# A change to a kernel

A Trainium2 kernel in Tile for eight cores. Each change is traced through the code before it is run; then its result is given, and at the end why.

## The inputs

From the reference program:

~~~python
kernel_name = 'mk_flamingo_gated_d1_seqx_r8_fe298c'
~~~

The reference program's inputs, by name, type and shape, before any split over the cores:

~~~text
x: bfloat16 [32, 56, 256]
ctx_2048: bfloat16 [32, 1500, 256]
g_xattn: bfloat16 [1]
g_ffn: bfloat16 [1]
L0_xattn_Wq: bfloat16 [256, 256]
L0_xattn_Wk: bfloat16 [256, 256]
L0_xattn_Wv: bfloat16 [256, 256]
L0_ffn_W_gate: bfloat16 [16, 256]
L0_ffn_W_qkv: bfloat16 [768, 256]
~~~

## The kernel

This version passes the check below.

~~~python
import concourse.bass as bass
import concourse.tile as tile
from concourse import mybir
BF = mybir.dt.bfloat16
F32 = mybir.dt.float32
U32 = mybir.dt.uint32
ACTF = mybir.ActivationFunctionType
ALU = mybir.AluOpType
AX = mybir.AxisListType
ENG = mybir.EngineType
NB = 4
NT = 56
D = 256
CT = 125
NCH = 12
NC = NB * NCH
GROUPS = [(0, 2), (2, 2), (4, 4), (8, 4)] + [(12 + 4 * i, 4) for i in range(9)]
NG = len(GROUPS)
LOC = {}
for _g, (_a, _n) in enumerate(GROUPS):
    for _k in range(_n):
        LOC[_a + _k] = (_g, _k)
SC8 = 8 ** -0.5
GS = 18
def input_shard_spec():
    ax = ("core_a", "core_b", "hbm")
    return {"x": (ax, None, None), "ctx_2048": (ax, None, None)}
def kernel(tc, ins, outs):
    with tc.manual_schedule(engines={ENG.PE, ENG.Activation, ENG.DVE, ENG.Pool}):
        body(tc, ins, outs)
def body(tc, ins, outs):
    nc = tc.nc
    x, ctx = ins["x"], ins["ctx_2048"]
    out = outs[0]
    Wq, Wk, Wv = ins["L0_xattn_Wq"], ins["L0_xattn_Wk"], ins["L0_xattn_Wv"]
    Wg, Wqkv = ins["L0_ffn_W_gate"], ins["L0_ffn_W_qkv"]
    with (
        tc.sbuf_pool(name="const", bufs=1) as cp,
        tc.sbuf_pool(name="work", bufs=2) as wp,
        tc.psum_pool(name="ps_s", bufs=3) as psS,
        tc.psum_pool(name="ps_x", bufs=1) as psX,
        tc.psum_pool(name="ps_y", bufs=1) as psY,
    ):
        nc.scalar.preload_act_table_set("natural_log_exp_and_others")
        ident = cp.tile([128, 128], BF, name="ident")
        nc.gpsimd.memset(ident[:], 1.0)
        nc.gpsimd.affine_select(out=ident[:], in_=ident[:], pattern=[[-1, 128]], compare_op=ALU.is_equal,
                                fill=0.0, base=0, channel_multiplier=1)
        ctx_sb = [cp.tile([CT, NCH, D], BF, name=f"ctx{b}") for b in range(NB)]
        xx = cp.tile([128, 2, D], BF, name="xx")
        xt = [xx[:, p] for p in range(2)]
        wcat = cp.tile([128, 2, 2, D], BF, name="wcat")
        wq_n = cp.tile([128, 2, D], BF, name="wq_n")
        wqkv_n = cp.tile([128, 6, D], BF, name="wqkv_n")
        wg_n = cp.tile([16, D], BF, name="wg_n")
        gx = cp.tile([128, 2], BF, name="gx")
        nc.vector.memset(xx[:], 0.0)
        warm = cp.tile([128, 512], BF, name="warm")
        nc.vector.memset(warm[:], 0.0)
        ctx_v = [ctx[b].rearrange("(p j) d -> p j d", j=NCH) for b in range(NB)]
        x_v = x[:].rearrange("(p b) n d -> b n p d", b=2)
        nc.sync.dma_start(out=ctx_sb[0][:, 0:2, :], in_=ctx_v[0][:, 0:2, :])
        nc.scalar.dma_start(out=xx[0:NT], in_=x_v[0])
        nc.scalar.dma_start(out=xx[64:64 + NT], in_=x_v[1])
        nc.sync.dma_start(out=wcat[:, 0], in_=Wk[:].rearrange("(i two) c -> i two c", two=2))
        nc.sync.dma_start(out=wcat[:, 1], in_=Wv[:].rearrange("(i two) c -> i two c", two=2))
        nc.scalar.dma_start(out=wq_n[:], in_=Wq[:].rearrange("(h i) c -> i h c", i=128))
        nc.sync.dma_start(out=ctx_sb[0][:, 2:4, :], in_=ctx_v[0][:, 2:4, :])
        nc.sync.dma_start(out=ctx_sb[0][:, 4:8, :], in_=ctx_v[0][:, 4:8, :])
        nc.sync.dma_start(out=ctx_sb[0][:, 8:, :], in_=ctx_v[0][:, 8:, :])
        nc.sync.dma_start(out=gx[:, 0:1], in_=ins["g_xattn"][:].unsqueeze(0).to_broadcast([128, 1]))
        nc.sync.dma_start(out=gx[:, 1:2], in_=ins["g_ffn"][:].unsqueeze(0).to_broadcast([128, 1]))
        for b in range(1, NB):
            nc.sync.dma_start(out=ctx_sb[b][:], in_=ctx_v[b])
        nc.sync.dma_start(out=wqkv_n[:], in_=Wqkv[:].rearrange("(h i) c -> i h c", i=128))
        nc.sync.dma_start(out=wg_n[:], in_=Wg[:])
        eps6 = cp.tile([128, 1], F32, name="eps6")
        nc.vector.memset(eps6[:], 1e-6)
        eps5 = cp.tile([128, 1], F32, name="eps5")
        nc.vector.memset(eps5[:], 1e-5)
        bm4 = cp.tile([128, 2, 2], BF, name="bm4")
        bm16 = cp.tile([128, 8], BF, name="bm16")
        with nc.allow_low_precision(reason="exact 0/1 masks"):
            nc.vector.tensor_reduce(bm4[:], ident[:].rearrange("p (j g d i) -> p g i j d", j=4, g=2, i=2), AX.XY, ALU.add)
            nc.vector.tensor_reduce(bm16[:], ident[:].rearrange("p (a d) -> p a d", a=8), AX.X, ALU.add)
        kT = [cp.tile([128, 2, n, 128], BF, name=f"kT{g}") for g, (_, n) in enumerate(GROUPS)]
        kv = [cp.tile([CT, n, 32, GS], BF, name=f"kv{g}") for g, (_, n) in enumerate(GROUPS)]
        for g in range(NG):
            nc.vector.memset(kv[g][:, :, 16:32, 16:17], 1.0)
        NP = 5
        P = [cp.tile([128, 32, 64], BF, name=f"P{i}") for i in range(NP)]
        for t in P:
            nc.gpsimd.memset(t[:, :, NT:64], 0.0)
        for g in range(NG):
            nc.gpsimd.memset(kT[g][:, :, :, CT:128], 0.0)
        qbd = [cp.tile([128, 2, 4, NT], BF, name=f"qbd{b}") for b in range(NB)]
        att = [cp.tile([128, 32, 8], F32, name=f"att{p}") for p in range(2)]
        for p in range(2):
            nc.gpsimd.memset(att[p][:], 0.0)
        acc = [cp.tile([128, 16, 17], F32, name=f"acc{b}") for b in range(NB)]
        def X(shape, dt, nm):
            return psX.tile(shape, dt, name=nm, tag="x")
        def Y(shape, dt, nm):
            return psY.tile(shape, dt, name=nm, tag="y")
        wps = Y([128, 512], F32, "warm")
        for _ in range(6):
            nc.tensor.matmul(wps[:], ident[:], warm[:], start=True, stop=True)
        wkvT = cp.tile([128, 4, 2, 128], BF, name="wkvT")
        wqT = cp.tile([128, 2, 2, 128], BF, name="wqT")
        def prep(srcs, dst, permute, alloc, eng):
            ps = alloc([128, 2, 2, 128], BF, "wt")
            for h in range(2):
                for c in range(2):
                    nc.tensor.transpose(ps[:, h, c], srcs[h][:, 128 * c:128 * c + 128], ident[:])
            if permute:
                eng(dst.rearrange("p h c (g d i) -> p (h c g) d i", d=8, i=2),
                    ps[:].rearrange("p h c (g i d) -> p (h c g) d i", i=2, d=8))
            else:
                eng(dst, ps[:])
        def rsqrt_(dst, src, scale, epst, n, tag):
            t = wp.tile([128, n], F32, name="rs" + tag)
            p = src.shape[0]
            nc.scalar.activation(t[0:p], src, ACTF.Ln, bias=epst[0:p], scale=scale)
            nc.scalar.activation(dst, t[0:p], ACTF.Exp, scale=-0.5)
        def qpath(p, alloc, evac):
            st = wp.tile([128, 6], F32, name="stq")
            mv = wp.tile([128, 2], F32, name="mvq")
            nc.vector.bn_stats(st[:], xt[p])
            nc.vector.bn_aggr(mv[:], st[:])
            yield
            rstd = wp.tile([128, 1], F32, name="rstdq")
            rsqrt_(rstd[:], mv[:, 1:2], 1.0, eps5, 1, "lnq")
            if p == 1:
                yield
            h = wp.tile([128, D], BF, name="hq")
            nc.vector.tensor_scalar(h[:], xt[p], mv[:, 0:1], rstd[:], ALU.subtract, ALU.mult)
            yield
            ps = alloc([128, 2, 128], BF, "hT")
            for c in range(2):
                nc.tensor.transpose(ps[:, c, :], h[:, 128 * c:128 * c + 128], ident[:])
            hT = wp.tile([128, 2, 128], BF, name="hTq")
            evac(hT[:], ps[:])
            yield
            ps = alloc([128, 2, 8, 8, 2], F32, "qps")
            for c in range(2):
                nc.tensor.matmul(ps[:], hT[:, c, :], wqT[:, :, c], start=(c == 0), stop=(c == 1))
            q = wp.tile([128, 16, 8, 2], F32, name="q_f", bufs=1)
            sq = wp.tile([128, 16, 8, 2], F32, name="q_sq", bufs=1)
            pq = ps[:].rearrange("p h g d i -> p (h g) d i")
            if p == 0:
                nc.scalar.activation(sq[:], pq, ACTF.Square)
                nc.vector.tensor_copy(q[:], pq)
            else:
                nc.vector.tensor_copy(q[:], pq)
                nc.gpsimd.tensor_tensor(sq[:], q[:], q[:], ALU.mult)
                yield
            ss = wp.tile([128, 16, 2], F32, name="q_ss")
            nc.vector.tensor_reduce(ss[:], sq[:].rearrange("p g d i -> p g i d"), AX.X, ALU.add)
            yield
            r = wp.tile([128, 16, 2], F32, name="q_r")
            rsqrt_(r[:].rearrange("p g i -> p (g i)"), ss[:].rearrange("p g i -> p (g i)"), 0.125, eps6, 32, "q")
            yield
            qh = wp.tile([128, 16, 8, 2], BF, name="q_h")
            (nc.vector if p == 0 else nc.gpsimd).tensor_tensor(
                qh[:], q[:], r[:].unsqueeze(2).to_broadcast([128, 16, 8, 2]), ALU.mult)
            yield
            pt = alloc([128, 2, 128], BF, "qT")
            qf = qh[:].rearrange("p g d i -> p (g d i)")
            for c in range(2):
                nc.tensor.transpose(pt[:, c, :], qf[:, 128 * c:128 * c + 128], ident[:])
            qT = wp.tile([128, 2, 128], BF, name="qT_sb")
            evac(qT[:], pt[:])
            for b2 in range(2):
                b = 2 * p + b2
                for c in range(2):
                    eng = nc.vector if (b, c) == (0, 0) else nc.gpsimd
                    eng.tensor_tensor(
                        qbd[b][:, c], qT[:, c, 64 * b2:64 * b2 + NT].unsqueeze(1).to_broadcast([128, 4, NT]),
                        bm4[:].rearrange("p g i -> p (g i)").unsqueeze(2).to_broadcast([128, 4, NT]), ALU.mult)
                if b == 0:
                    yield
            yield
        cTs, rss, kns = {}, {}, {}
        def st_T(G, alloc=None, evac=None):
            c0, n = GROUPS[G]
            b, k0 = c0 // NCH, c0 % NCH
            ps = (alloc or Y)([128, 2, n, 128], BF, "cT")
            for k in range(n):
                for c in range(2):
                    nc.tensor.transpose(ps[:, c, k, 0:CT], ctx_sb[b][:, k0 + k, 128 * c:128 * c + 128],
                                        ident[0:CT, 0:CT])
            cTs[G] = wp.tile([128, 2, n, CT], BF, name="cT_sb", bufs=3)
            (evac or nc.vector.tensor_copy)(cTs[G][:], ps[:, :, :, 0:CT])
            rss[G] = wp.tile([CT, n, 16, 2], F32, name="kss", bufs=3)
        def st_KV(u, alloc=None, mode="pool"):
            G, k = LOC[u]
            cT = cTs[G]
            ps = (alloc or X)([128, 32, 16], F32, "kvp")
            for c in range(2):
                nc.tensor.matmul(ps[0:CT], cT[:, c, k], wkvT[:, :, c], start=(c == 0), stop=(c == 1))
            kk = kv[G][:, k, 0:16, 0:16]
            sq = wp.tile([CT, 16, 8, 2], F32, name="ksq", bufs=2)
            if mode == "act":
                nc.scalar.activation(sq[:].rearrange("p g d i -> p g (d i)"), ps[0:CT, 0:16], ACTF.Square)
                nc.vector.tensor_copy(kk, ps[0:CT, 0:16])
                nc.vector.tensor_reduce(rss[G][:, k], sq[:].rearrange("p g d i -> p g i d"), AX.X, ALU.add)
                return lambda: nc.scalar.copy(kv[G][:, k, 16:32, 0:16], ps[0:CT, 16:32])
            if mode == "evac":
                nc.scalar.copy(kv[G][:, k, :, 0:16], ps[0:CT])
            else:
                nc.vector.tensor_copy(kv[G][:, k, :, 0:16], ps[0:CT])
            nc.gpsimd.tensor_tensor(sq[:].rearrange("p g d i -> p g (d i)"), kk, kk, ALU.mult)
            if mode == "last":
                return lambda: nc.vector.tensor_reduce(rss[G][:, k], sq[:].rearrange("p g d i -> p g i d"),
                                                       AX.X, ALU.add)
            t1 = wp.tile([CT, 16, 4, 2], F32, name="kt1", bufs=2)
            nc.gpsimd.tensor_tensor(t1[:], sq[:, :, 0:4], sq[:, :, 4:8], ALU.add)
            t2 = wp.tile([CT, 16, 2, 2], F32, name="kt2", bufs=2)
            nc.gpsimd.tensor_tensor(t2[:], t1[:, :, 0:2], t1[:, :, 2:4], ALU.add)
            nc.gpsimd.tensor_tensor(rss[G][:, k], t2[:, :, 0], t2[:, :, 1], ALU.add)
        rts = {}
        lns = {}
        def st_LN(G):
            n = GROUPS[G][1]
            lns[G] = wp.tile([CT, n * 32], F32, name="rsk")
            nc.scalar.activation(lns[G][:], rss[G][:].rearrange("p k g i -> p (k g i)"), ACTF.Ln, bias=eps6[0:CT],
                                 scale=0.125)
        def st_EX(G):
            rts[G] = wp.tile([CT, GROUPS[G][1], 16, 2], BF, name="kr_r", bufs=3)
            nc.scalar.activation(rts[G][:].rearrange("p k g i -> p (k g i)"), lns[G][:], ACTF.Exp, scale=-0.5)
        def st_LE(G):
            st_LN(G)
            st_EX(G)
        def st_mul(G):
            n = GROUPS[G][1]
            kn = wp.tile([CT, n, 16, 8, 2], BF, name="kn", bufs=2)
            kns[G] = kn
            for k in range(n):
                nc.vector.tensor_tensor(
                    kn[:, k], kv[G][:, k, 0:16, 0:16].rearrange("p g (d i) -> p g d i", i=2),
                    rts[G][:, k].unsqueeze(2).to_broadcast([CT, 16, 8, 2]), ALU.mult)
        def st_kT(G, alloc=None, evac=None):
            c0, n = GROUPS[G]
            ps = (alloc or Y)([128, 2, n, 128], BF, "kTp")
            for k in range(n):
                kf = kns[G][:, k].rearrange("p g d i -> p (g d i)")
                for h in range(2):
                    nc.tensor.transpose(ps[:, h, k, 0:CT], kf[:, 128 * h:128 * h + 128], ident[0:CT, 0:CT])
            (evac or nc.vector.tensor_copy)(kT[G][:, :, :, 0:CT], ps[:, :, :, 0:CT])
        pairs = {}
        def st_S(c):
            b = c // NCH
            pr = [psS.tile([128, 2, 512], F32, name="s", tag="s") for _ in range(2)]
            pairs[c] = pr
            for h in range(2):
                for j in range(4):
                    sl = slice(32 * j, 32 * j + 32)
                    nc.tensor.matmul(pr[j // 2][:, j % 2, 224 * h:224 * h + 224], kT[LOC[c][0]][sl, h, LOC[c][1]],
                                     qbd[b][sl, h].rearrange("p a n -> p (a n)"), start=(h == 0), stop=True,
                                     skip_group_check=True)
        def st_E(c, t):
            Pt = P[c % NP]
            nc.scalar.activation(
                Pt[:, 16 * t:16 * t + 16, 0:NT].rearrange("p (j s) n -> p j s n", j=2),
                pairs[c][t][:, :, 0:448].rearrange("p j (s n) -> p j s n", n=NT), ACTF.Exp, scale=SC8)
        def st_PV(c, n=2):
            b = c // NCH
            ps = Y([128, 16, 17], F32, "pv")
            first = True
            for cc in range(c, c + n):
                Pt = P[cc % NP]
                for j in range(4):
                    for h in range(2):
                        for g2 in range(2):
                            sidx = (j * 2 + h) * 2 + g2
                            gp = 8 * h + 2 * j + g2
                            nc.tensor.matmul(ps[:, gp], Pt[0:CT, 2 * sidx:2 * sidx + 2].rearrange("p a n -> p (a n)"),
                                             kv[LOC[cc][0]][:, LOC[cc][1], 16 + gp, 0:17], start=first,
                                             stop=(cc == c + n - 1),
                                             skip_group_check=True)
                            first = False
            if c % NCH == 0:
                nc.vector.tensor_copy(acc[b][:], ps[:])
            else:
                nc.vector.tensor_tensor(acc[b][:], ps[:], acc[b][:], ALU.add)
        def finish(b):
            p, b2 = b // 2, b % 2
            rec = wp.tile([128, 16], F32, name="rec")
            nc.vector.reciprocal(rec[:], acc[b][:, :, 16])
            av = att[p][:].rearrange("p (g two) d -> p g two d", two=2)
            for o in range(2):
                nc.vector.tensor_tensor(
                    av[64 * b2:64 * b2 + NT, :, o, :], acc[b][64 * o:64 * o + NT, :, 8 * o:8 * o + 8],
                    rec[64 * o:64 * o + NT].unsqueeze(2).to_broadcast([NT, 16, 8]), ALU.mult)
        tg = cp.tile([128, 2], F32, name="tg")
        cmask = cp.tile([128, 8, NT], BF, name="cmask")
        iota16 = cp.tile([128, 16], F32, name="iota16")
        ebuf = cp.tile([128, 16, 64], BF, name="ebuf")
        vbd = [cp.tile([128, 2, 17], BF, name=f"vbd{b2}") for b2 in range(2)]
        w2T = cp.tile([128, 2, 6, 128], BF, name="w2T")
        wgT = cp.tile([128, 2, 16], BF, name="wgT")
        def gates():
            gs = cp.tile([128, 2], F32, name="gs")
            nc.gpsimd.tensor_scalar(gs[:], gx[:], 0.0, 2.0, ALU.is_ge, ALU.mult)
            nc.gpsimd.tensor_scalar(gs[:], gs[:], -1.0, None, ALU.add)
            ga = cp.tile([128, 2], F32, name="ga")
            nc.gpsimd.tensor_tensor(ga[:], gx[:], gs[:], ALU.mult)
            yield
            ge = cp.tile([128, 2], F32, name="ge")
            nc.scalar.activation(ge[:], ga[:], ACTF.Exp, scale=-2.0)
            gl = cp.tile([128, 2], F32, name="gl")
            nc.scalar.activation(gl[:], ge[:], ACTF.Ln, bias=1.0)
            gd = cp.tile([128, 2], F32, name="gd")
            nc.scalar.activation(gd[:], gl[:], ACTF.Exp, scale=-1.0)
            yield
            gn = cp.tile([128, 2], F32, name="gn")
            nc.gpsimd.tensor_scalar(gn[:], ge[:], -1.0, 1.0, ALU.mult, ALU.add)
            nc.gpsimd.tensor_tensor(gn[:], gn[:], gs[:], ALU.mult)
            nc.gpsimd.tensor_tensor(tg[:], gn[:], gd[:], ALU.mult)
            yield
        def ffn_memsets():
            nc.gpsimd.memset(cmask[:], 0.0)
            for b2 in range(2):
                sl = slice(64 * b2, 64 * b2 + 64)
                nc.gpsimd.affine_select(out=cmask[sl], in_=cmask[sl], pattern=[[0, 8], [-1, NT]],
                                        compare_op=ALU.is_ge, fill=-1e30, base=0, channel_multiplier=1)
            nc.gpsimd.iota(iota16[:], pattern=[[1, 16]], base=0, channel_multiplier=0,
                           allow_small_or_imprecise_dtypes=True)
            nc.gpsimd.memset(ebuf[:], 0.0)
            for b2 in range(2):
                nc.gpsimd.memset(vbd[b2][:], 0.0)
                for o in range(2):
                    nc.gpsimd.memset(vbd[b2][64 * o:64 * o + 64, o, 16:17], 1.0)
        def prep_ffn(k0):
            ps = X([128, 2, 3, 128], BF, "wt")
            for ch in range(2):
                for k in range(3):
                    nc.tensor.transpose(ps[:, ch, k], wqkv_n[:, k0 + k, 128 * ch:128 * ch + 128], ident[:])
            nc.vector.tensor_copy(w2T[:, :, k0:k0 + 3], ps[:])
            if k0 == 0:
                ps = Y([128, 2, 16], BF, "wt")
                for ch in range(2):
                    nc.tensor.transpose(ps[:, ch], wg_n[:, 128 * ch:128 * ch + 128], ident[0:16, 0:16])
                nc.vector.tensor_copy(wgT[:], ps[:])
        def ffn(p, res):
            x1 = wp.tile([128, D], F32, name="x1")
            nc.vector.scalar_tensor_tensor(x1[:], att[p][:].rearrange("p h d -> p (h d)"), tg[:, 0:1], xt[p],
                                           ALU.mult, ALU.add)
            st = wp.tile([128, 6], F32, name="stf")
            mv = wp.tile([128, 2], F32, name="mvf")
            nc.vector.bn_stats(st[:], x1[:])
            nc.vector.bn_aggr(mv[:], st[:])
            yield
            rstd = wp.tile([128, 1], F32, name="rstdf")
            rsqrt_(rstd[:], mv[:, 1:2], 1.0, eps5, 1, "lnf")
            yield
            hb = wp.tile([128, D], BF, name="hf")
            nc.vector.tensor_scalar(hb[:], x1[:], mv[:, 0:1], rstd[:], ALU.subtract, ALU.mult)
            yield
            ps = X([128, 2, 128], BF, "hT")
            for c in range(2):
                nc.tensor.transpose(ps[:, c, :], hb[:, 128 * c:128 * c + 128], ident[:])
            hT = wp.tile([128, 2, 128], BF, name="hTf")
            nc.vector.tensor_copy(hT[:], ps[:])
            yield
            pg = Y([128, 2, 256], F32, "pg")
            for c in range(2):
                nc.tensor.matmul(pg[:, 1, 0:16], hT[:, c], wgT[:, c], start=(c == 0), stop=(c == 1))
            for h in range(2):
                for c in range(2):
                    nc.tensor.matmul(pg[:, 0, 128 * h:128 * h + 128], w2T[:, c, h], hT[:, c],
                                     start=(c == 0), stop=(c == 1))
            pkv = X([128, 2, 16, 16], F32, "pkv")
            for c in range(2):
                nc.tensor.matmul(pkv[:], hT[:, c], w2T[:, c, 2:6], start=(c == 0), stop=(c == 1))
            lg = wp.tile([128, 16], F32, name="lg")
            nc.vector.tensor_copy(lg[:], pg[:, 1, 0:16])
            mx = wp.tile([128, 8], F32, name="mx")
            nc.vector.max(mx[:], lg[:])
            mi = wp.tile([128, 8], U32, name="mi")
            nc.vector.max_index(mi[:], mx[:], lg[:])
            nmx = wp.tile([128, 1], F32, name="nmx")
            nc.vector.tensor_scalar(nmx[:], mx[:, 0:1], -1.0, None, ALU.mult)
            mif = wp.tile([128, 1], F32, name="mif")
            nc.vector.tensor_copy(mif[:], mi[:, 0:1])
            qTf = wp.tile([128, 2, 128], BF, name="qTf")
            if p == 0:
                nc.vector.tensor_copy(qTf[:].rearrange("p a b -> p (a b)"), pg[:, 0])
            else:
                nc.scalar.copy(qTf[:].rearrange("p a b -> p (a b)"), pg[:, 0])
            oh = wp.tile([128, 16], F32, name="oh")
            nc.vector.tensor_scalar(oh[:], iota16[:], mif[:], None, ALU.is_equal)
            tmp = wp.tile([128, 2, 16, 16], F32, name="ktmp", bufs=1)
            sel = wp.tile([128, 2, 16], F32, name="sel")
            def select(kq):
                nc.vector.tensor_tensor(tmp[:, kq], pkv[:, kq].rearrange("p h d -> p d h"),
                                        oh[:].unsqueeze(1).to_broadcast([128, 16, 16]), ALU.mult)
                nc.vector.tensor_reduce(sel[:, kq], tmp[:, kq], AX.X, ALU.add)
            select(0)
            krep = wp.tile([128, 8, 16], BF, name="krep")
            nc.vector.tensor_copy(krep[:], sel[:, 0:1, :].to_broadcast([128, 8, 16]))
            yield
            eg = wp.tile([128, 16], F32, name="eg")
            se = wp.tile([128, 1], F32, name="se")
            nc.scalar.activation(eg[:], lg[:], ACTF.Exp, bias=nmx[:], accum_out=se[:])
            yield
            pkT = Y([128, 128], BF, "pkT")
            nc.tensor.transpose(pkT[:], krep[:].rearrange("p a d -> p (a d)"), ident[:])
            kTs = wp.tile([128, 128], BF, name="kTs")
            nc.vector.tensor_copy(kTs[:], pkT[:])
            kbd = wp.tile([128, 2, 8, NT], BF, name="kbd", bufs=1)
            for b2 in range(2):
                nc.vector.tensor_tensor(
                    kbd[:, b2], kTs[:, 64 * b2:64 * b2 + NT].unsqueeze(1).to_broadcast([128, 8, NT]),
                    bm16[:].unsqueeze(2).to_broadcast([128, 8, NT]), ALU.mult)
            select(1)
            top1 = wp.tile([128, 1], F32, name="top1")
            nc.vector.reciprocal(top1[:], se[:])
            yield
            pas = [alloc([128, 448], F32, "pa") for alloc in (X, Y)]
            for h in range(2):
                nc.tensor.matmul(pas[h][:], ident[:], cmask[:], start=True, stop=False, skip_group_check=True)
                for b2 in range(2):
                    sl = slice(64 * b2, 64 * b2 + 64)
                    nc.tensor.matmul(pas[h][sl], qTf[:, h, sl], kbd[:, b2], start=False, stop=True,
                                     skip_group_check=True)
            for b2 in range(2):
                sl = slice(64 * b2, 64 * b2 + 64)
                for o in range(2):
                    nc.gpsimd.tensor_scalar(vbd[b2][64 * o:64 * o + 64, o, 0:16], sel[sl, 1], top1[sl], None, ALU.mult)
            am = wp.tile([128, 2, 8], F32, name="am")
            asb = wp.tile([128, 2, 8, NT], F32, name="asb", bufs=1)
            def soft(h):
                nc.scalar.activation(ebuf[:, 8 * h:8 * h + 8, 0:NT], asb[:, h], ACTF.Exp, scale=0.25)
            for h in range(2):
                pav = pas[h][:].rearrange("p (h k) -> p h k", k=NT)
                nc.vector.tensor_reduce(am[:, h], pav, AX.X, ALU.max)
                nc.vector.tensor_tensor(asb[:, h], pav, am[:, h].unsqueeze(2).to_broadcast([128, 8, NT]), ALU.subtract)
                if p == 1:
                    soft(h)
            yield
            if p == 0:
                soft(0)
                soft(1)
            yield
            pe = X([128, 8, 128], BF, "pe")
            ev = ebuf[:].rearrange("p (j two) k -> p j (two k)", two=2)
            eT = wp.tile([128, 8, 128], BF, name="eT", bufs=1)
            for j in range(8):
                nc.tensor.transpose(pe[:, j], ev[:, j], ident[:])
            for h in range(2):
                nc.vector.tensor_copy(eT[:, 4 * h:4 * h + 4], pe[:, 4 * h:4 * h + 4])
            yield
            py = Y([128, 8, 34], F32, "py")
            for j in range(8):
                for b2 in range(2):
                    sl = slice(64 * b2, 64 * b2 + 64)
                    nc.tensor.matmul(py[sl, j], eT[:, j, sl], vbd[b2][:].rearrange("p o e -> p (o e)"),
                                     start=True, stop=True)
            pyv = py[:].rearrange("p j (o e) -> p (j o) e", o=2)
            ry = wp.tile([128, 16], F32, name="ry")
            nc.vector.reciprocal(ry[:], pyv[:, :, 16])
            yn = wp.tile([128, 16, 16], F32, name="yn")
            nc.vector.tensor_tensor(yn[:], pyv[:, :, 0:16], ry[:].unsqueeze(2).to_broadcast([128, 16, 16]), ALU.mult)
            xo = wp.tile([128, D], BF, name="xo")
            nc.vector.scalar_tensor_tensor(xo[:], yn[:].rearrange("p h d -> p (h d)"), tg[:, 1:2], x1[:],
                                           ALU.mult, ALU.add)
            res[p] = xo
            yield
        every = [cp.tile([128, 8, D], BF, name=f"every{p}") for p in range(2)]
        out_v = out[:].rearrange("(r q b) n f -> q b n r f", q=2, b=2)
        def send(p, xo):
            with tc.collective(replica_groups=[list(range(8))], shared_outs=[every[p][:]], sems=1) as cc:
                (recv,) = cc.sems
                cc.remote_dma_broadcast_einops(every[p][:], xo[:], remote_sem=recv, repeat="R p f -> S p R f")
                cc.wait_inc(recv, 16, acquire=[every[p][:]])
            for b2 in range(2):
                nc.sync.dma_start(out=out_v[p, b2], in_=every[p][64 * b2:64 * b2 + NT])
        def S_(shape, dt, nm):
            return psS.tile(shape, dt, name=nm, tag="s")
        vcopy, acopy = nc.vector.tensor_copy, nc.scalar.copy
        q0 = qpath(0, S_, acopy)
        q1 = qpath(1, X, vcopy)
        ga = gates()
        ffn_memsets()
        next(q0)
        next(q0)
        st_T(0, S_, acopy)
        prep([wcat[:, 0, 0], wcat[:, 1, 0]], wkvT[:, 0:2], True, X, vcopy)
        prep([wcat[:, 0, 1], wcat[:, 1, 1]], wkvT[:, 2:4], False, Y, acopy)
        next(q0)
        prep([wq_n[:, 0], wq_n[:, 1]], wqT[:], True, S_, vcopy)
        v0 = st_KV(0, X, "act")
        v1 = st_KV(1, Y, "act")
        next(q0)
        st_LN(0)
        st_EX(0)
        v0()
        st_T(1, S_, acopy)
        next(q0)
        st_mul(0)
        next(q0)
        v1()
        v2 = st_KV(2, X, "act")
        v3 = st_KV(3, Y, "act")
        st_kT(0, S_, vcopy)
        next(q0)
        st_LN(1)
        st_EX(1)
        v2()
        v3()
        st_T(2, S_, acopy)
        st_mul(1)
        next(ga)
        st_KV(4, X, "evac")
        st_kT(1, Y, vcopy)
        st_KV(5, S_, "evac")
        res = {}
        f0, f1 = ffn(0, res), ffn(1, res)
        pre, mid, post, act = {}, {}, {}, {}
        def at(d, t, f, *a):
            d.setdefault(t, []).append((f, a))
        at(mid, 0, st_KV, 6)
        at(pre, 0, st_T, 3)
        at(mid, 0, st_KV, 7)
        at(post, 0, lambda: next(q0))
        at(post, 1, st_LE, 2)
        at(post, 1, st_mul, 2)
        at(pre, 2, st_kT, 2)
        for G in range(3, NG):
            A, n = GROUPS[G]
            if G > 3:
                at(pre, max(A - 12, 1), st_T, G)
            for k in range(n):
                at(mid, A - 8 + k if G > 3 else (1, 1, 2, 3)[k], st_KV, A + k)
            at(post, A - 3, st_LE, G)
            at(post, A - 3, st_mul, G)
            at(pre, A - 2, st_kT, G)
        for t in range(8, 20):
            at(post, t, lambda: next(q1, None))
        for t in (20, 22):
            at(post, t, lambda: next(ga))
        at(post, 40, prep_ffn, 0)
        at(post, 41, prep_ffn, 3)
        for t in (26, 28, 30, 42, 43, 44, 45, 46):
            at(post, t, lambda: next(f0))
        for t in (27, 43, 45):
            at(act, t, lambda: next(f0))
        tail_red = None
        for c in range(NC):
            st_S(c)
            st_E(c, 0)
            for f, a in post.get(c, []):
                if f is st_LE:
                    st_LN(*a)
            for f, a in act.get(c, []):
                f(*a)
            st_E(c, 1)
            for f, a in post.get(c, []):
                if f is st_LE:
                    st_EX(*a)
            for f, a in mid.get(c, []):
                u = a[0]
                r = f(u, None, "last" if u >= 8 and u % 4 == 3 else "pool")
            if c % 2 and c > 1:
                st_PV(c - 3, 2 if c < NC - 1 else 3)
                if c % NCH == 1:
                    finish((c - 13) // NCH)
            for f, a in pre.get(c, []):
                f(*a)
            if tail_red:
                tail_red()
            tail_red = r if c in mid else None
            for f, a in post.get(c, []):
                if f is not st_LE:
                    f(*a)
        st_PV(NC - 1, 1)
        finish(NB - 1)
        for _ in range(3):
            next(f1)
        for _ in f0:
            pass
        send(0, res[0])
        for _ in f1:
            pass
        send(1, res[1])
~~~

## The check

Each version is built for the chip and then run in the instruction-level simulator with its race detector on. The run must end, and the outputs must be finite and agree with the reference within bounds. A version can fail by a data race, a semaphore race, a deadlock, NaN or inf, wrong values, a read of memory that it has not written, or a refusal by the build. The simulator fills memory that was never written with NaN and refuses most reads of bytes that still belong to an earlier tile. Tile gives a tile its slot at its first write; tiles of one tag take their slots in the order in which the code first writes them, while other ready work may be reordered; a deadlock over slots is found when the kernel is built.

## Change 1, to the kernel above

~~~diff
--- before.py
+++ after.py
@@ -93,11 +93,15 @@
             nc.gpsimd.memset(t[:, :, NT:64], 0.0)
         for g in range(NG):
             nc.gpsimd.memset(kT[g][:, :, :, CT:128], 0.0)
+        bm16f = cp.tile([128, 8, NT], BF, name="bm16f")
+        nc.gpsimd.tensor_copy(bm16f[:], bm16[:].unsqueeze(2).to_broadcast([128, 8, NT]))
         qbd = [cp.tile([128, 2, 4, NT], BF, name=f"qbd{b}") for b in range(NB)]
         att = [cp.tile([128, 32, 8], F32, name=f"att{p}") for p in range(2)]
         for p in range(2):
             nc.gpsimd.memset(att[p][:], 0.0)
         acc = [cp.tile([128, 16, 17], F32, name=f"acc{b}") for b in range(NB)]
+        def S_(shape, dt, nm):
+            return psS.tile(shape, dt, name=nm, tag="s")
         def X(shape, dt, nm):
             return psX.tile(shape, dt, name=nm, tag="x")
         def Y(shape, dt, nm):
@@ -263,9 +267,9 @@
             nc.scalar.activation(
                 Pt[:, 16 * t:16 * t + 16, 0:NT].rearrange("p (j s) n -> p j s n", j=2),
                 pairs[c][t][:, :, 0:448].rearrange("p j (s n) -> p j s n", n=NT), ACTF.Exp, scale=SC8)
-        def st_PV(c, n=2):
+        def st_PV(c, n=2, alloc=None):
             b = c // NCH
-            ps = Y([128, 16, 17], F32, "pv")
+            ps = (alloc or Y)([128, 16, 17], F32, "pv")
             first = True
             for cc in range(c, c + n):
                 Pt = P[cc % NP]
@@ -363,18 +367,44 @@
             hT = wp.tile([128, 2, 128], BF, name="hTf")
             nc.vector.tensor_copy(hT[:], ps[:])
             yield
-            pg = Y([128, 2, 256], F32, "pg")
-            for c in range(2):
-                nc.tensor.matmul(pg[:, 1, 0:16], hT[:, c], wgT[:, c], start=(c == 0), stop=(c == 1))
-            for h in range(2):
+            tail = p == 1
+            AX_, AY_ = (S_, S_) if tail else (X, Y)
+            if tail:
+                pg = X([128, 16], F32, "pgate")
+                pq = Y([128, 2, 128], F32, "pqT")
+            pkv = AX_([128, 2, 16, 16], F32, "pkv")
+            if tail:
+                pas = [S_([128, 448], F32, "pa") for _ in range(2)]
+            def mm_gate():
                 for c in range(2):
-                    nc.tensor.matmul(pg[:, 0, 128 * h:128 * h + 128], w2T[:, c, h], hT[:, c],
-                                     start=(c == 0), stop=(c == 1))
-            pkv = X([128, 2, 16, 16], F32, "pkv")
-            for c in range(2):
-                nc.tensor.matmul(pkv[:], hT[:, c], w2T[:, c, 2:6], start=(c == 0), stop=(c == 1))
+                    nc.tensor.matmul(pg[:], hT[:, c], wgT[:, c], start=(c == 0), stop=(c == 1), skip_group_check=True)
+            def mm_q():
+                for h in range(2):
+                    for c in range(2):
+                        nc.tensor.matmul(pq[:, h], w2T[:, c, h], hT[:, c], start=(c == 0), stop=(c == 1),
+                                         skip_group_check=True)
+            def mm_kv(k0, k1):
+                for c in range(2):
+                    nc.tensor.matmul(pkv[:, k0:k1], hT[:, c], w2T[:, c, 2 + 2 * k0:2 + 2 * k1], start=(c == 0 and k0 == 0),
+                                     stop=(c == 1), skip_group_check=True)
+            def mm_mask(h):
+                nc.tensor.matmul(pas[h][:], ident[:], cmask[:], start=True, stop=False, skip_group_check=True)
+            if tail:
+                mm_gate()
+                mm_kv(0, 1)
+                mm_q()
+                mm_kv(1, 2)
+                mm_mask(0)
+                mm_mask(1)
+            else:
+                mm_kv(0, 2)
+                yield
+                pgq = Y([128, 272], F32, "pgq")
+                pg, pq = pgq[:, 256:272], pgq[:, 0:256].rearrange("p (h n) -> p h n", h=2)
+                mm_gate()
+                mm_q()
             lg = wp.tile([128, 16], F32, name="lg")
-            nc.vector.tensor_copy(lg[:], pg[:, 1, 0:16])
+            nc.vector.tensor_copy(lg[:], pg[:])
             mx = wp.tile([128, 8], F32, name="mx")
             nc.vector.max(mx[:], lg[:])
             mi = wp.tile([128, 8], U32, name="mi")
@@ -385,9 +415,9 @@
             nc.vector.tensor_copy(mif[:], mi[:, 0:1])
             qTf = wp.tile([128, 2, 128], BF, name="qTf")
             if p == 0:
-                nc.vector.tensor_copy(qTf[:].rearrange("p a b -> p (a b)"), pg[:, 0])
+                nc.vector.tensor_copy(qTf[:], pq[:])
             else:
-                nc.scalar.copy(qTf[:].rearrange("p a b -> p (a b)"), pg[:, 0])
+                nc.scalar.copy(qTf[:], pq[:])
             oh = wp.tile([128, 16], F32, name="oh")
             nc.vector.tensor_scalar(oh[:], iota16[:], mif[:], None, ALU.is_equal)
             tmp = wp.tile([128, 2, 16, 16], F32, name="ktmp", bufs=1)
@@ -412,14 +442,16 @@
             for b2 in range(2):
                 nc.vector.tensor_tensor(
                     kbd[:, b2], kTs[:, 64 * b2:64 * b2 + NT].unsqueeze(1).to_broadcast([128, 8, NT]),
-                    bm16[:].unsqueeze(2).to_broadcast([128, 8, NT]), ALU.mult)
+                    bm16f[:], ALU.mult)
             select(1)
             top1 = wp.tile([128, 1], F32, name="top1")
             nc.vector.reciprocal(top1[:], se[:])
             yield
-            pas = [alloc([128, 448], F32, "pa") for alloc in (X, Y)]
+            if not tail:
+                pas = [alloc([128, 448], F32, "pa") for alloc in (X, Y)]
+                mm_mask(0)
+                mm_mask(1)
             for h in range(2):
-                nc.tensor.matmul(pas[h][:], ident[:], cmask[:], start=True, stop=False, skip_group_check=True)
                 for b2 in range(2):
                     sl = slice(64 * b2, 64 * b2 + 64)
                     nc.tensor.matmul(pas[h][sl], qTf[:, h, sl], kbd[:, b2], start=False, stop=True,
@@ -443,15 +475,16 @@
                 soft(0)
                 soft(1)
             yield
-            pe = X([128, 8, 128], BF, "pe")
             ev = ebuf[:].rearrange("p (j two) k -> p j (two k)", two=2)
             eT = wp.tile([128, 8, 128], BF, name="eT", bufs=1)
-            for j in range(8):
-                nc.tensor.transpose(pe[:, j], ev[:, j], ident[:])
             for h in range(2):
+                if h == 0 or tail:
+                    pe = (X, Y)[h]([128, 8, 128], BF, "pe")
+                for j in range(4 * h, 4 * h + 4):
+                    nc.tensor.transpose(pe[:, j], ev[:, j], ident[:])
                 nc.vector.tensor_copy(eT[:, 4 * h:4 * h + 4], pe[:, 4 * h:4 * h + 4])
             yield
-            py = Y([128, 8, 34], F32, "py")
+            py = (S_ if tail else Y)([128, 8, 34], F32, "py")
             for j in range(8):
                 for b2 in range(2):
                     sl = slice(64 * b2, 64 * b2 + 64)
@@ -476,8 +509,6 @@
                 cc.wait_inc(recv, 16, acquire=[every[p][:]])
             for b2 in range(2):
                 nc.sync.dma_start(out=out_v[p, b2], in_=every[p][64 * b2:64 * b2 + NT])
-        def S_(shape, dt, nm):
-            return psS.tile(shape, dt, name=nm, tag="s")
         vcopy, acopy = nc.vector.tensor_copy, nc.scalar.copy
         q0 = qpath(0, S_, acopy)
         q1 = qpath(1, X, vcopy)
@@ -532,21 +563,21 @@
             if G > 3:
                 at(pre, max(A - 12, 1), st_T, G)
             for k in range(n):
-                at(mid, A - 8 + k if G > 3 else (1, 1, 2, 3)[k], st_KV, A + k)
-            at(post, A - 3, st_LE, G)
-            at(post, A - 3, st_mul, G)
+                at(mid, A - 9 + k if G > 3 else (1, 1, 2, 3)[k], st_KV, A + k)
+            at(post, max(A - 4, 5), st_LE, G)
+            at(post, max(A - 4, 5), st_mul, G)
             at(pre, A - 2, st_kT, G)
         for t in range(8, 20):
             at(post, t, lambda: next(q1, None))
         for t in (20, 22):
             at(post, t, lambda: next(ga))
+        at(post, 39, prep_ffn, 3)
         at(post, 40, prep_ffn, 0)
-        at(post, 41, prep_ffn, 3)
-        for t in (26, 28, 30, 42, 43, 44, 45, 46):
+        for t in (26, 28, 30, 41, 42, 44, 45, 46, 47):
             at(post, t, lambda: next(f0))
-        for t in (27, 43, 45):
+        for t in (27, 43, 46):
             at(act, t, lambda: next(f0))
-        tail_red = None
+        due = []
         for c in range(NC):
             st_S(c)
             st_E(c, 0)
@@ -559,22 +590,25 @@
             for f, a in post.get(c, []):
                 if f is st_LE:
                     st_EX(*a)
+            reds = []
             for f, a in mid.get(c, []):
                 u = a[0]
                 r = f(u, None, "last" if u >= 8 and u % 4 == 3 else "pool")
+                if r:
+                    reds.append(r)
             if c % 2 and c > 1:
                 st_PV(c - 3, 2 if c < NC - 1 else 3)
                 if c % NCH == 1:
                     finish((c - 13) // NCH)
             for f, a in pre.get(c, []):
                 f(*a)
-            if tail_red:
-                tail_red()
-            tail_red = r if c in mid else None
+            for r in due:
+                r()
+            due = reds
             for f, a in post.get(c, []):
                 if f is not st_LE:
                     f(*a)
-        st_PV(NC - 1, 1)
+        st_PV(NC - 1, 1, X)
         finish(NB - 1)
         for _ in range(3):
             next(f1)
~~~

### Trace

**Step 1. Hunks in order.**
- `bm16f` [128, 8, 56] BF, 896 bytes per partition, filled by GpSimd; `S_` moves up.
- `st_PV` gains `alloc`.
- `ffn`: gate, q, kv and mask matmuls become helpers. For p = 1, `pg` is on X, `pq` on Y, and `pkv` and two `pas` on tag "s". For p = 0, `pkv` is on X, then a new yield, then `pgq` [128, 272] on Y.
- The `qTf` copies take 3-D shapes, `kbd` reads `bm16f`, and the masks are placed by `tail`.
- `pe` is split over X and Y for p = 1; `py` goes on "s" for p = 1.
- Loop: `st_KV` at A-9+k, `st_LE`/`st_mul` at max(A-4, 5), `prep_ffn(3)` at 39, f0 nexts moved, `tail_red` becomes lists `reds`/`due`.
- The last `st_PV` uses X.

**Step 2. `bm16f`.** Its source `bm16` is written by the `tensor_reduce` into `bm16[:]`, printed before the kT memsets. The copy is SBUF to SBUF on GpSimd, with no PSUM operand. That Vector reduce needs only `ident`, an earlier GpSimd product, so no cycle forms. In `kbd` both inputs are [128, 8, 56].

**Step 3. f0 advances.** Yields for p = 0: stats 1, rstd 2, hb 3, hT 4, kv 5, krep 6, eg 7, top1 8, am/asb 9, soft 10, eT 11, xo 12. Nexts in time order: post 26, act 27, post 28, post 30, post 41, post 42, act 43, post 44, post 45, act 46, post 46, post 47. That is twelve, and `res[p] = xo` precedes yield 12. The act calls land on rstd, eg and soft, each on the Scalar engine. `att[0]` is finished at c = 13 and 25, before 26; `tg` comes at 22. The weights from `prep_ffn` at 39 and 40 precede the kv matmuls at 41 and the gate at 42.

**Step 4. Does the long-lived `pkv` on X collide?** It is written at 41 and last read by `select(1)` at 44. The last KV is A = 44, k = 3, at 38; `prep_ffn` uses X at 39 and 40; q1 ends by 19. Nothing takes X between 41 and 44. `pgq` on Y at 42 is read by the `lg` and `qTf` copies in the same advance, before `st_PV` at 43. `pkT` at 44, `pas` at 45, `pe` at 46 and `py` at 47 each follow their predecessor's readers. `st_PV(NC - 1, 1, X)` follows the `eT` copies out of `pe`.

**Step 5. Written bits in the shared banks.** In `pgq`, the gate pair completes columns 256:272 before `mm_q` starts. Each q start clears bits but not data, and each group is finished before the next one opens. In tail `pkv`, c = 0, k0 = 0 has start True and clears the bank; c = 1 adds. Then k0 = 1 runs with start False: columns 256:512 have clear bits, so c = 0 overwrites and c = 1 adds. This is the idiom the Trainium skill gives under PSUM, with first_mm only on the first matmul in the bank and disjoint columns. Weight slices are 2:4 and 4:6, together the old 2:6. `pas` starts with a mask over all 128 partitions and 448 columns, and the later start=False products add to it in a bank holding nothing else.

**Step 6. Can Vector read `pkv[:, 0]` while PE writes `pkv[:, 1]`?** They share a bank, which the Trainium skill's PSUM page calls a collision. Here `mm_kv(1, 2)` is issued before `select(0)`, and Tile orders same-bank accesses of two engines within a tensor. The same dependency orders the `lg` read after `mm_q` in `pgq`.

**Step 7. Tail slots.** "s" has three slots: `pkv`, `pas[0]` and `pas[1]` fill them, first written in that order. The earlier pairs are released by `st_E`. `py` is the fourth and takes the `pkv` slot, whose last reader `select(1)` precedes. X runs hT, `pg`, `pe` for h = 0; Y runs `pq`, `pkT`, `pe` for h = 1. The readers `lg`, `qTf` and `kTs` come earlier in each case. With h = 1, j = 4..7 are written and 4:8 is read, so no unwritten half is touched.

**Step 8. Names.** `pq`, `pg` and `pas` are closure variables assigned before each helper is called. `pg[:]` on a sliced view yields [128, 16]; `pq` viewed as [128, 2, 128] matches `qTf[:]`.

**Step 9. Loop stages.** G = 4 (A = 12): `st_T` at 1, KV 12..15 at 3..6, reduce of 15 at 7, LE at 8, kT at 10, use at 12. G = 5 (A = 16): T 4, KV 7..10, reduce 11, LE 12, kT 14. Last, A = 44: T 32, KV 35..38, reduce 39, LE 40, kT 42. G = 3: KV at 1, 1, 2, 3, reduce 4, LE 5. Thus `rss` is complete before each Ln. At c = 3, mid holds 11 ("last") and then 12 (pool); a single `r` would lose 11's callback, but `reds.append(r)` keeps it. `cT_sb` with three slots: G = 5 at c = 4 reuses G = 2, whose KVs ended at c = 0. `kss` G = 6 at c = 11 reuses G = 3, read at 5.

**Step 10. Does `ksq` with bufs=2 deadlock at c = 4?** KV 11 and KV 12 take both slots at c = 3. KV 13 at c = 4 needs a slot, and 11's deferred reader, the Vector reduce, is printed later in c = 4. But the last reader of 12's slot is its own `t1` add, earlier on GpSimd, so GpSimd's 13 multiply need not wait for that reduce.

What precedes the reduce on Vector: the kv copy of 13, needing PE's KV matmul and X; then `st_T(5)`'s copy, needing PE transposes and the Y and `cT_sb` slots. X is freed by 12's Vector copy. PE's work is `st_S(4)`, using kT[2] from c = 2, then KV 13, then the transposes. The Exps at c = 4 need only those scores and P slots. None needs GpSimd's 13 multiply or anything queued behind it. The reduce itself needs 11's multiply, earlier on GpSimd. The reduce comes later in the text than 13's multiply, but no cycle forms, since nothing before the reduce on Vector needs that multiply. At later boundaries (15 at 6, 16 at 7, 17 at 8) the reduce at 7 is issued before 17's request.

**Step 11. Other reuse.** f1's use of `ebuf`, `vbd`, `kbd`, `asb` and `eT` follows f0's in text, and tracked accesses order them. `kn` with two slots: mul at A-4, kT at A-2, next mul at A. The 896 added bytes are small growth.

**Step 12. Weighing.** No certain fault was found. The riskiest new access is KV 13's write into a `ksq` slot while 11's slot waits for its deferred reduce; 12's slot is free after its `t1` add, and nothing before `for r in due: r()` on Vector waits for the multiply. Second is `pkv` filled in halves, closed by `start=(c == 0 and k0 == 0)`. The forecast is a pass, with the remaining risk a slot deadlock at build.

Verdict before the run: it passes the check (chance of passing: 83 in 100).

### Result

The version passed the check.

## Why change 1 passed

A near version read memory that it had not written, or went out of bounds:

~~~text
concourse.bass_interp.WorkerFailure: Worker process crashed during simulation: 1 (exit code 1), 2 (exit code 1), 3 (exit code 1), 4 (exit code 1), 5 (exit code 1), 6 (exit code 1), 7 (exit code 1), 8 (exit code 1)
Worker 1 raised RuntimeError: Attempt to read data for sbuf tensor kss_475 (id: 120) accessed memory that's partially uninitialized
(The other workers' errors are in this exception's `raised`, and on stderr.)
~~~

From that version to this one:

~~~diff
--- before.py
+++ after.py
@@ -565,6 +565,6 @@
             for k in range(n):
                 at(mid, A - 9 + k if G > 3 else (1, 1, 2, 3)[k], st_KV, A + k)
-            at(post, A - 4, st_LE, G)
-            at(post, A - 4, st_mul, G)
+            at(post, max(A - 4, 5), st_LE, G)
+            at(post, max(A - 4, 5), st_mul, G)
             at(pre, A - 2, st_kT, G)
         for t in range(8, 20):
@@ -578,5 +578,5 @@
         for t in (27, 43, 46):
             at(act, t, lambda: next(f0))
-        tail_red = None
+        due = []
         for c in range(NC):
             st_S(c)
@@ -591,7 +591,10 @@
                 if f is st_LE:
                     st_EX(*a)
+            reds = []
             for f, a in mid.get(c, []):
                 u = a[0]
                 r = f(u, None, "last" if u >= 8 and u % 4 == 3 else "pool")
+                if r:
+                    reds.append(r)
             if c % 2 and c > 1:
                 st_PV(c - 3, 2 if c < NC - 1 else 3)
@@ -600,7 +603,7 @@
             for f, a in pre.get(c, []):
                 f(*a)
-            if tail_red:
-                tail_red()
-            tail_red = r if c in mid else None
+            for r in due:
+                r()
+            due = reds
             for f, a in post.get(c, []):
                 if f is not st_LE:
~~~

The change most easily breaks at c = 3. `A - 9 + k` puts KV 12 in the same trip as KV 11, which G = 3 places there through `(1, 1, 2, 3)[k]`. KV 11 runs in mode "last", so the only write of `rss[3][:, 3]` is the reduce it returns; KV 12 runs as "pool" and returns None.

`reds.append(r)` keeps 11's callback, and `for r in due` issues it at c = 4. `st_LN(3)` then comes at c = 5, because `max(A - 4, 5)` gives 5 for A = 8. For the later groups the last KV is at A - 6, the reduce at A - 5 and the Ln at A - 4.

The near version breaks both points. `tail_red = r` keeps only 12's None, and `A - 4` puts `st_LN(3)` at c = 4, before that trip's reduce point. Its message names a partly uninitialized `kss` tile. By elimination that is `rss[3]`: k = 0..2 are written and k = 3 is not, while every other group is fully written before its Ln. A list alone would still leave the Ln at 4 ahead of the reduce (not run).

The starting kernel was protected by KV 12 at c = 4 and the Ln at A - 3 = 5. The rule is the check's: memory must be written before it is read.

On a chip. No chip run of this version is shown, and a pass in the simulator leaves that open.

The trace in hindsight. Step 9 decided it: it ran the stages by hand, saw that "a single `r` would lose 11's callback", and put G = 3's reduce at 4 and its LE at 5, which is exactly what the near version lacked. Step 12 ranked the `ksq` slot wait above this pair, though the near run failed on the pair. The pass settles step 10's doubt about a slot deadlock at c = 4, and in the simulator step 5's `pkv` filled in halves.

To carry over. When a schedule shift puts two stage calls in one trip, check that each deferred write they return is kept, and that every reader of its buffer is issued after the trip that runs it.
